# A change to a kernel

A Trainium2 kernel in raw Bass. Each change is traced through the code before it is run; then its result is given, and at the end why.

## The inputs

The reference program's inputs, by name, type and shape:

~~~text
x: float32 [6250, 64]
src: int32 [206250]
dst: int32 [206250]
edge_attr_32: float32 [206250, 32]
L0_gnn_W1: float32 [160, 64]
L0_gnn_b1: float32 [64]
L0_gnn_W2: float32 [64, 64]
L0_gnn_b2: float32 [64]
L0_gnn_Wa1: float32 [160, 64]
L0_gnn_ba1: float32 [64]
L0_gnn_Wa2: float32 [64, 1]
L0_gnn_ba2: float32 [1]
L0_gnn_Wu1: float32 [128, 64]
L0_gnn_bu1: float32 [64]
L0_gnn_Wu2: float32 [64, 64]
L0_gnn_bu2: float32 [64]
~~~

## The kernel

This version passes the check below. Parts that the changes do not touch are left out, as marked.

~~~python
import concourse.bass as bass
from concourse import mybir
from contextlib import ExitStack
F32 = mybir.dt.float32
BF16 = mybir.dt.bfloat16
I32 = mybir.dt.int32
ALU = mybir.AluOpType
ACT = mybir.ActivationFunctionType
AX = mybir.AxisListType
def build(nc, x, src, dst, ef, W1, b1, W2, b2, Wa1, ba1, Wa2, ba2, Wu1, bu1, Wu2, bu2, out):
    N, D = x.shape
    E, DE = ef.shape
    U = W2.shape[0]
    P = 128
    H2 = 2 * U
    TG = 20
    GE = TG * P
    NG = -(-E // GE)
    LAST = NG - 1
    TQ = 4
    NQ = TG // TQ
    TL = -(-(E - LAST * GE) // (TQ * P)) * TQ
    DUP = LAST * GE + TL * P - E
    WIN = P - DE
    NT = -(-N // P)
    NP = NT * P
    LT = N - (NT - 1) * P
    NBT = 4
    NB = NT // NBT
    NU = (NB + 2) // 2 * 2
    assert NT == NB * NBT + 1 and NU > NB and NU < LAST - 2 and H2 == P and DE * TQ == P and NG % 2 == 1 and NB % 2 == 0
    PIECES = [(0, NT // 3), (NT // 3, 2 * NT // 3), (2 * NT // 3, NT)]
    EPS = 1e-5
    LOW = -3.0e38
    p_tab = nc.dram_tensor("p_tab", (N, H2), F32).ap()
    q_tab = nc.dram_tensor("q_tab", (N, H2), F32).ap()
    ctx = ExitStack()
    with ctx:
        def sb(name, shape, dt=F32):
            return ctx.enter_context(nc.sbuf_tensor(name, shape, dt))
        def sem(name):
            return ctx.enter_context(nc.semaphore(name))
        def flat(t):
            return t[:].rearrange("p a b -> p (a b)")
        ident = sb("ident", [P, P])
        iota = sb("iota", [P, P])
        row_no = sb("row_no", [P, 1])
        ones = sb("ones", [P, P])
        tile0 = sb("tile0", [P, NT])
        mask = sb("mask", [P, TL])
        sel = sb("sel", [TG, TG, P], BF16)
        w_p = sb("w_p", [D, H2])
        w_q = sb("w_q", [D + 1, H2])
        wa2 = sb("wa2", [P, U])
        wa2h = sb("wa2h", [P, U])
        ba2c = sb("ba2c", [P, 1])
        w2e = sb("w2e", [U + 1, U])
        wu1h = sb("wu1h", [D + 1, U])
        wu1a = sb("wu1a", [U, U])
        wu2e = sb("wu2e", [U + 1, D])
        x_sb = sb("x_sb", [P, NT, D])
        hT = sb("hT", [D + 1, NU * NBT * P])
        stat = sb("stat", [P, 6, NT])
        first_i = sb("first_i", [1, NG], I32)
# ... lines 65 to 71 left out
        bad = sb("bad", [P, 3])
# ... lines 73 to 78 left out
        bad1 = sb("bad1", [1, 4])
        flag = sb("flag", [1, 1], I32)
# ... lines 81 to 95 left out
        gmax = sb("gmax", [1, 1])
        neg_max = sb("neg_max", [P, NG])
        fade = sb("fade", [P, 2])
        w = sb("w", [P, TG])
        wm = sb("wm", [P, TG])
        v = sb("v", [P, TG, U + 1])
        acc = sb("acc", [U + 1, NP])
        ref = sb("ref", [U + 1, NP])
        rows65 = U + 1
        zall = sb("zall", [P, 1])
        rz = sb("rz", [P, 1])
        su = sb("su", [U + 1, 2, NBT * P])
        h_p, h_q = (flat(z)[0:D + 1, k * NBT * P:(k + 2) * NBT * P].rearrange("p (a n) -> p a n", a=2) for k in (0, 2))
        pr, qr = (flat(th)[:, k * NBT * H2:(k + 2) * NBT * H2].rearrange("p (a t u) -> p a t u", a=2, t=NBT) for k in (0, 2))
        xc = flat(p_rows)[:, 0:NT * D].rearrange("p (t d) -> p t d", d=D)
        sq = flat(comb)[:, 0:NT * D].rearrange("p (t d) -> p t d", d=D)
        hn = flat(comb)[:, NT * D:(NT + 2 * NBT) * D].rearrange("p (a t d) -> p a t d", a=2, t=NBT)
        thu = flat(th)[0:U, 0:2 * NBT * P].rearrange("p (a n) -> p a n", a=2)
        y = flat(s2)[:, 0:2 * NBT * D].rearrange("p (a t d) -> p a t d", a=2, t=NBT)
        hot_g = flat(hot)[:, 0:TG * P].rearrange("p (t n) -> p t n", t=TG)
        bank = [ctx.enter_context(nc.psum_tensor(f"bank{i}", [P, 512], F32)) for i in range(6)]
        ps_prep = ctx.enter_context(nc.psum_tensor("ps_prep", [P, 1024], F32))
        ps_efT = ps_prep[:, 0:TG * DE]
        ps_relT = ps_prep[0:TG, TG * DE:TG * DE + P]
        ps_row = bank[0:2]
        ps_z = bank[2:4]
        ps_part = bank[4]
        ps_small = bank[5]
        ps_hT = bank[0:2]
        ps_p = bank[2:4]
        ps_q = [bank[4], ps_prep[:, 0:512]]
        ps_ww = bank[5]
        ps_u = bank[2:4]
        ps_y = [bank[4], ps_prep[:, 0:512]]
        (zeroed, ident_ok, const_ok, sel_ok, w_ld, w_ld2, first_ld, halved, low_ok, dve_step) = (
            sem(n) for n in ("zeroed", "ident_ok", "const_ok", "sel_ok", "w_ld", "w_ld2", "first_ld", "halved", "low_ok", "dve_step"))
        xc_ok, sq_ok, std_ok, ww_done, ww_ok, scale_ok = (
            sem(n) for n in ("xc_ok", "sq_ok", "std_ok", "ww_done", "ww_ok", "scale_ok"))
        x_ld = [sem(f"x_ld{h}") for h in range(len(PIECES))]
        (base_ok, baseB_done, baseB_ok, var_ok, rstd_ok, hn_ok, hT_done, hst_ok, hT_ok, p_done, p_ok, hq_ok, q_done, q_ok, uh_done, uh_ok) = (
            sem(n) for n in ("base_ok", "baseB_done", "baseB_ok", "var_ok", "rstd_ok", "hn_ok", "hT_done", "hst_ok", "hT_ok",
                             "p_done", "p_ok", "hq_ok", "q_done", "q_ok", "uh_done", "uh_ok"))
# ... lines 138 to 150 left out
        (bad_ok, badT_done, flag_ok) = (sem(n) for n in ("bad_ok", "badT_done", "flag_ok"))
# ... lines 152 to 162 left out
        def wait(eng, s, n):
            if not (isinstance(n, int) and n <= 0):
                eng.wait_ge(s, n)
# ... lines 166 to 178 left out
        def batches(eng, body):
            body(0, 0, NBT)
            body(1, 1, NBT)
            with eng.Fori(1, NB // 2 - 1) as pair:
                body(pair * 2, 0, NBT)
                body(pair * 2 + 1, 1, NBT)
            body(NB - 2, 0, NBT)
            body(NB - 1, 1, NBT)
            body(NB, 0, 1)
        def is_last(g):
            return isinstance(g, int) and g == LAST
        def following(g):
            return tuple(g + k if not isinstance(g, int) or g + k <= LAST else None for k in (1, 2))
        def tiles(g):
            return TL if is_last(g) else TG
        def edge0(g):
            return E - TL * P if is_last(g) else g * GE
        def per(a, g, n):
            return (g - a) * (n // 2) + n
        def stored(eng, st):
            eng.wait_ge(st[0], 16 * (NB // 2 + 1))
            eng.wait_ge(st[1], 16 * (NB // 2))
        def nodes_of(b, ahead):
            if not isinstance(b, int) or b + ahead < NB:
                return NBT
            return 1 if b + ahead == NB else 0
        def parts(t, q):
            return t[:, q * TQ:(q + 1) * TQ, :]
        def load_src(eng, g, a, s):
            e0, T = edge0(g), tiles(g)
            eng.dma_start(src_i[:, a, 0:T], src[bass.ds(e0, T * P)].rearrange("(p t) -> p t", t=T)).then_inc(s, 16)
        def load_edges(eng, g, a, s):
            e0, T = edge0(g), tiles(g)
            eng.dma_start(dst_i[:, a, 0:T], dst[bass.ds(e0, T * P)].rearrange("(p t) -> p t", t=T)).then_inc(s, 16)
            eng.dma_start(ef_sb[:, a, 0:T * DE], ef[bass.ds(e0, T * P), :].rearrange("(p t) f -> p (t f)", t=T)).then_inc(s, 16)
        x_t = x[0:(NT - 1) * P, :].rearrange("(t p) d -> p t d", p=P)
        p_t = p_tab[0:(NT - 1) * P, :].rearrange("(t p) d -> p t d", p=P)
        q_t = q_tab[0:(NT - 1) * P, :].rearrange("(t p) d -> p t d", p=P)
        out_t = out[0:(NT - 1) * P, :].rearrange("(t p) d -> p t d", p=P)
        WS = 16 * (2 * 2 + 9)
        block = ctx.enter_context(nc.Block())
        @block.sync
        def _(sp):
            for h, (t0, t1) in enumerate(PIECES):
                t1 = min(t1, NT - 1)
                sp.dma_start(x_sb[:, t0:t1, :], x_t[:, t0:t1, :]).then_inc(x_ld[h], 16)
            sp.wait_ge(zeroed, 1)
            sp.dma_start(x_sb[0:LT, NT - 1, :], x[(NT - 1) * P:N, :]).then_inc(x_ld[-1], 16)
            with nc.allow_non_contiguous_dma(reason="one dst of each group"):
                sp.dma_start(first_i[:, 0:LAST], dst[0:LAST * GE].rearrange("(a g e) -> a g e", a=1, e=GE)[:, :, 0]).then_inc(first_ld, 16)
            sp.dma_start(first_i[:, LAST:NG], dst[E - TL * P:E - TL * P + 1][None, :]).then_inc(first_ld, 16)
            for a in range(2):
                sp.dma_start(q_win[WIN:P, a, 0:U], W1[2 * D:2 * D + DE, :]).then_inc(w_ld2, 16)
                sp.dma_start(q_win[WIN:P, a, U:H2], Wa1[2 * D:2 * D + DE, :]).then_inc(w_ld2, 16)
            def load_group(g, a):
                wait(sp, prep_done, g - 1)
                load_edges(sp, g, a, ld[a])
                if not (isinstance(g, int) and g < 2):
                    sp.wait_ge(gath[a][NQ - 1], per(a, g - 2, 16 * TQ))
                load_src(sp, g, a, src_ld[a])
            load_group(0, 0)
            load_group(1, 1)
            sp.dma_start(wa2[:], Wa2.rearrange("a b -> b a").broadcast_to([P, U])).then_inc(w_ld2, 16)
            sp.dma_start(ba2c[:], ba2[None, :].broadcast_to([P, 1])).then_inc(w_ld2, 16)
            sp.dma_start(w2e[0:U, :], W2).then_inc(w_ld2, 16)
            sp.dma_start(w2e[U:U + 1, :], b2[None, :]).then_inc(w_ld2, 16)
            sp.dma_start(wu1h[0:D, :], Wu1[0:D, :]).then_inc(w_ld2, 16)
            sp.dma_start(wu1h[D:D + 1, :], bu1[None, :]).then_inc(w_ld2, 16)
            sp.dma_start(wu1a[:], Wu1[D:D + U, :]).then_inc(w_ld2, 16)
            sp.dma_start(wu2e[0:U, :], Wu2).then_inc(w_ld2, 16)
            sp.dma_start(wu2e[U:U + 1, :], bu2[None, :]).then_inc(w_ld2, 16)
            def store_rows(tab, tab_t, rows, rows_ok, st):
                def store(b, a, nt):
                    sp.wait_ge(rows_ok, b + 1)
                    if nt > 1:
                        sp.dma_start(tab_t[:, bass.ds(b * NBT, NBT), :], rows[:, a, :, :]).then_inc(st[a], 16)
                    else:
                        sp.dma_start(tab[(NT - 1) * P:N, :], rows[0:LT, a, 0, :]).then_inc(st[a], 16)
                return store
            batches(sp, store_rows(p_tab, p_t, pr, p_ok, p_st))
            batches(sp, store_rows(q_tab, q_t, qr, q_ok, q_st))
            groups(sp, lambda g, a: None if isinstance(g, int) and g < 2 else load_group(g, a))
            def store_out(b, a, nt):
                sp.wait_ge(y_ok, b + 1)
                if nt > 1:
                    sp.dma_start(out_t[:, bass.ds(b * NBT, NBT), :], y[:, a, :, :]).then_inc(out_st[a], 16)
                else:
                    sp.dma_start(out[(NT - 1) * P:N, :], y[0:LT, a, 0, :]).then_inc(out_st[a], 16)
            batches(sp, store_out)
            sp.wait_ge(out_st[0], 16 * (NB // 2 + 1))
            sp.wait_ge(out_st[1], 16 * (NB // 2))
        @block.gpsimd
        def _(pool):
            nc.gpsimd.memset(x_sb[:, NT - 1, :], 0.0).then_inc(zeroed, 1)
            nc.gpsimd.memset(ones[:], 1.0).then_inc(const_ok, 1)
            nc.gpsimd.memset(ident[:], 0.0).then_inc(zeroed, 1)
            nc.gpsimd.memset(mask[:], 0.0).then_inc(zeroed, 1)
            nc.gpsimd.iota(iota[:], [[1, P]], base=0, channel_multiplier=0, allow_small_or_imprecise_dtypes=True).then_inc(const_ok, 1)
            nc.gpsimd.iota(row_no[:], [[0, 1]], base=0, channel_multiplier=-1, allow_small_or_imprecise_dtypes=True).then_inc(const_ok, 1)
            pool.wait_ge(zeroed, 3)
            nc.gpsimd.affine_select(out=ident[:], in_=ident[:], compare_op=ALU.not_equal, fill=1.0,
                                    base=0, pattern=[[-1, P]], channel_multiplier=1).then_inc(ident_ok, 1)
            nc.gpsimd.affine_select(out=mask[:], in_=mask[:], compare_op=ALU.is_gt, fill=1.0,
                                    base=DUP, pattern=[[-1, TL]], channel_multiplier=-TL).then_inc(const_ok, 1)
            pool.wait_ge(ident_ok, 1)
            pool.wait_ge(const_ok, 4)
            nc.gpsimd.memset(h_q[D:D + 1, :, :], 1.0).then_inc(const_ok, 1)
            pool.wait_ge(const_ok, 5)
            nc.gpsimd.memset(hT[D:D + 1, 0:NP], 1.0).then_inc(const_ok, 1)
            pool.wait_ge(const_ok, 6)
            nc.gpsimd.memset(hT[:, NP:], 1.0).then_inc(const_ok, 1)
            pool.wait_ge(const_ok, 7)
            nc.gpsimd.memset(su[U:U + 1, :, :], 1.0).then_inc(const_ok, 1)
            pool.wait_ge(const_ok, 8)
            nc.gpsimd.memset(acc[:], 0.0).then_inc(low_ok, 1)
            nc.gpsimd.memset(ref[:], LOW).then_inc(low_ok, 1)
            stored(pool, p_st)
            def gather(g, a):
                pool.wait_ge(src_ld[a], per(a, g, 16))
                for q in range(tiles(g) // TQ):
                    if not (isinstance(g, int) and g < 2):
                        pool.wait_ge(z_ok, (g - 2) * NQ + q + 1)
                        pool.sem_inc(turn, 1)
                    for t in range(q * TQ, (q + 1) * TQ):
                        pool.indirect_dma_start(p_rows[:, a, t * H2:(t + 1) * H2], None, p_tab,
                                                bass.IndirectOffsetOnAxis(src_i[:, a, t:t + 1], 0)).then_inc(gath[a][q], 16)
            groups(pool, gather)
            stored(pool, q_st)
            pool.wait_ge(flag_ok, 1)
            misfit = pool.value_load(flag[0:1, 0:1], min_val=0, max_val=1)
            with pool.If(misfit == 1):
                nc.gpsimd.iota(tile0[:], [[P, NT]], base=0, channel_multiplier=0,
                               allow_small_or_imprecise_dtypes=True).then_inc(g_step, 1)
                def gather_all(g):
                    pool.wait_ge(g_start, g + 1)
                    load_src(pool, g, 0, g_ld)
                    load_edges(pool, g, 0, g_ld)
                    pool.wait_ge(g_ld, (g + 1) * 48)
                    pool.sem_inc(turn, 1)
                    for t in range(tiles(g)):
                        pool.indirect_dma_start(p_rows[:, 0, t * H2:(t + 1) * H2], None, p_tab,
                                                bass.IndirectOffsetOnAxis(src_i[:, 0, t:t + 1], 0)).then_inc(g_gath, 16)
                        pool.indirect_dma_start(p_rows[:, 1, t * H2:(t + 1) * H2], None, q_tab,
                                                bass.IndirectOffsetOnAxis(dst_i[:, 0, t:t + 1], 0)).then_inc(g_gath, 16)
                gather_all(0)
                with pool.Fori(1, LAST) as g:
                    gather_all(g)
                gather_all(LAST)
        @block.scalar
        def _(act):
            act.dma_start(w_p[:, 0:U], W1[0:D, :]).then_inc(w_ld, 16)
            act.dma_start(w_p[:, U:H2], Wa1[0:D, :]).then_inc(w_ld, 16)
            act.dma_start(w_q[0:D, 0:U], W1[D:2 * D, :]).then_inc(w_ld, 16)
            act.dma_start(w_q[0:D, U:H2], Wa1[D:2 * D, :]).then_inc(w_ld, 16)
            act.dma_start(w_q[D:D + 1, 0:U], b1[None, :]).then_inc(w_ld, 16)
            act.dma_start(w_q[D:D + 1, U:H2], ba1[None, :]).then_inc(w_ld, 16)
            for h, (t0, t1) in enumerate(PIECES):
                act.wait_ge(xc_ok, h + 1)
                nc.scalar.activation(sq[:, t0:t1, :], xc[:, t0:t1, :], ACT.Square).then_inc(sq_ok, 1)
            act.wait_ge(var_ok, len(PIECES))
            nc.scalar.activation(stat[:, 3, :], stat[:, 0, :], ACT.Sqrt).then_inc(std_ok, 1)
            def node_rows(b, a, nt):
                n = nt * P
                act.wait_ge(hT_done, b + 1)
                wait(act, p_done, b - 1)
                nc.scalar.activation(h_p[0:D, a, 0:n], ps_hT[a][0:D, 0:n], ACT.Relu).then_inc(hst_ok, 1)
                nc.scalar.activation(hT[0:D, bass.ds(b * NBT * P, n)], ps_hT[a][0:D, 0:n], ACT.Relu).then_inc(hT_ok, 1)
            batches(act, node_rows)
            def copy_h(b, a, nt):
                wait(act, q_done, b - 1)
                act.sem_inc(turn, 1)
                nc.scalar.activation(h_q[0:D, a, 0:nt * P], hT[0:D, bass.ds(b * NBT * P, nt * P)], ACT.Copy).then_inc(hq_ok, 1)
            act.wait_ge(hT_ok, NB + 1)
            batches(act, copy_h)
            def window(g, a):
                wait(act, z_done, (g - 1) * NQ)
                node = act.value_load(base_i[0:1, bass.ds(g, 1)], min_val=0, max_val=N - WIN)
                act.dma_start(q_win[0:WIN, a, :], q_tab[bass.ds(node, WIN), :]).then_inc(win_ld[a], 16)
            def copy_efT(dst_a, T):
                for j in range(TQ):
                    last = nc.scalar.copy(comb[WIN:P, dst_a, 0:T * P].rearrange("p (q j e) -> p q j e", j=TQ, e=P)[:, :, j, :],
                                          ps_prep[j * DE:(j + 1) * DE, 0:T * DE].rearrange("p (q e) -> p q e", e=P))
                return last
            def copy_relT(g, a):
                act.wait_ge(prep_done, g + 1)
                wait(act, row_done, g * NQ)
                nc.scalar.copy(relT[0:tiles(g), :], ps_relT[0:tiles(g), :]).then_inc(relT_ok, 1)
            def one_hots(g, a, qs):
                qs = [q for q in qs if q < tiles(g) // TQ]
                for q in qs:
                    bank_q = ps_row[(q + a) % 2][0:WIN, :]
                    act.wait_ge(row_done, g * NQ + q + 1)
                    nc.scalar.activation(bank_q, bank_q, ACT.Abs, bias=row_no[0:WIN, :]).then_inc(abs_ok, 1)
                for q in qs:
                    act.wait_ge(abs_ok, g * NQ + q + 1)
                    nc.scalar.activation(comb[0:WIN, a, q * 512:(q + 1) * 512], ps_row[(q + a) % 2][0:WIN, :], ACT.Relu,
                                         scale=-1.0, bias=ones[0:WIN, 0:1]).then_inc(comb_ok, 1)
# ... lines 376 to 384 left out
            def group(g, a, units=False):
                nxt, nxt2 = following(g)
                if nxt is not None:
                    window(nxt, 1 - a)
                for q in range(tiles(g) // TQ):
                    act.wait_ge(z_ok, g * NQ + q + 1)
                    nc.scalar.activation(parts(th, q), parts(z, q), ACT.Tanh, scale=0.5).then_inc(th_ok, 1)
                    if nxt is not None:
                        if q == 1:
                            copy_efT(1 - a, tiles(nxt)).then_inc(efT_ok, 1)
                        one_hots(nxt, 1 - a, {0: [0, 1], 2: [2], 4: [3, 4]}.get(q, []))
                act.wait_ge(negm_ok, g + 1)
                nm = neg_max[:, bass.ds(g, 1)]
                nc.scalar.activation(w[:, 0:tiles(g)], lgb[:, 0:tiles(g)], ACT.Exp, bias=nm).then_inc(w_ok, 1)
                if not (isinstance(g, int) and g == 0):
                    nc.scalar.activation(fade[:, a:a + 1], neg_max[:, bass.ds(g - 1, 1)], ACT.Exp, scale=-1.0, bias=nm).then_inc(w_ok, 1)
                else:
                    nc.scalar.activation(fade[:, a:a + 1], row_no[:], ACT.Exp).then_inc(w_ok, 1)
                if nxt2 is not None:
                    copy_relT(nxt2, a)
                if units:
                    act.wait_ge(uh_done, g + 1)
                    act.sem_inc(turn, 1)
                    nc.scalar.activation(hT[0:U, bass.ds(g * NBT * P, NBT * P)], ps_row[a][0:U, :], ACT.Copy).then_inc(uh_ok, 1)
            groups(act, group, early=lambda g, a: group(g, a, units=True))
            act.wait_ge(flag_ok, 1)
            misfit = act.value_load(flag[0:1, 0:1], min_val=0, max_val=1)
            with act.If(misfit == 1):
                def group_any(g):
                    act.wait_ge(g_prep, g + 1)
                    copy_efT(0, tiles(g)).then_inc(g_efT, 1)
                    for q in range(tiles(g) // TQ):
                        act.wait_ge(g_zok, g * NQ + q + 1)
                        nc.scalar.activation(parts(th, q), parts(z, q), ACT.Tanh, scale=0.5).then_inc(g_th, 1)
                    act.wait_ge(g_negm, g + 1)
                    nc.scalar.activation(w[:, 0:tiles(g)], lgb[:, 0:tiles(g)], ACT.Exp, bias=neg_max[:, 1:2]).then_inc(g_w, 1)
                    nc.scalar.activation(fade[:, 0:1], neg_max[:, 0:1], ACT.Exp, scale=-1.0, bias=neg_max[:, 1:2]).then_inc(g_w, 1)
# ... lines 422 to 426 left out
            def fade_ref(b, a, nt):
                c = bass.ds(b * NBT * P, nt * P)
                nc.scalar.activation(ref[:, c], ref[:, c], ACT.Exp, bias=last_neg[0:rows65, :]).then_inc(refx_ok, 1)
            def update(b, a, nt):
                n = nt * P
                if nodes_of(b, 2):
                    fade_ref(b + 2, a, nodes_of(b, 2))
                act.wait_ge(u_ok, b + 1)
                wait(act, su_ok, b - 1)
                act.sem_inc(turn, 1)
                nc.scalar.activation(thu[:, a, 0:n], hT[0:U, bass.ds(b * NBT * P, n)], ACT.Tanh, scale=0.5).then_inc(thu_ok, 1)
            for b in range(2):
                fade_ref(b, b % 2, NBT)
            batches(act, update)
        @block.tensor
        def _(pe):
            pe.wait_ge(ident_ok, 1)
            pe.wait_ge(w_ld, 96)
            def transpose_rows(b, a, nt):
                pe.wait_ge(hn_ok, b + 1)
                wait(pe, hT_ok, b - 1)
                pe.sem_inc(turn, 1)
                for t in range(NBT):
                    last = nc.tensor.transpose(ps_hT[a][0:D, t * P:(t + 1) * P], hn[:, a, t, :], ident[:])
                last.then_inc(hT_done, 1)
            def node_rows(b, a, nt):
                if nodes_of(b, 1):
                    transpose_rows(b + 1, 1 - a, nodes_of(b, 1))
                pe.wait_ge(hst_ok, b + 1)
                wait(pe, p_ok, b - 1)
                for t in range(nt):
                    last = nc.tensor.matmul(ps_p[a][:, t * H2:(t + 1) * H2], h_p[0:D, a, t * P:(t + 1) * P], w_p[:], start=True, stop=True)
                last.then_inc(p_done, 1)
            transpose_rows(0, 0, NBT)
            batches(pe, node_rows)
            pe.wait_ge(const_ok, 8)
            pe.wait_ge(base_ok, 1)
            nc.tensor.matmul(ps_small[:, 0:NG], ones[0:1, :], base_f[:], start=True, stop=True).then_inc(baseB_done, 1)
            pe.wait_ge(w_ld2, WS)
            def q_rows(b, a, nt):
                pe.wait_ge(hq_ok, b + 1)
                wait(pe, q_ok, b - 1)
                for t in range(nt):
                    last = nc.tensor.matmul(ps_q[a][:, t * H2:(t + 1) * H2], h_q[:, a, t * P:(t + 1) * P], w_q[:], start=True, stop=True)
                last.then_inc(q_done, 1)
            batches(pe, q_rows)
            pe.wait_ge(baseB_ok, 1)
            pe.wait_ge(sel_ok, 1)
            pe.wait_ge(hT_ok, NB + 1)
            pe.wait_ge(q_ok, NB + 1)
            pe.wait_ge(p_ok, NB + 1)
            pe.wait_ge(halved, 3)
            nc.tensor.transpose(ps_ww[0:U, 0:rows65], w2e[:], ident[0:rows65, 0:rows65]).then_inc(ww_done, 1)
            pe.wait_ge(ww_ok, 1)
            nc.tensor.matmul(ps_ww[0:rows65, 0:U], w2T[:], wu1a[:], start=True, stop=True).then_inc(ww_done, 1)
            pe.wait_ge(ww_ok, 2)
            def transpose_ef(a, T):
                for q in range(T // TQ):
                    last = nc.tensor.transpose(ps_prep[:, q * P:(q + 1) * P], ef_sb[:, a, q * P:(q + 1) * P], ident[:])
                return last
            def prepare(g, a):
                pe.wait_ge(rel_ok, g + 1)
                pe.wait_ge(ld[a], per(a, g, 32))
                wait(pe, efT_ok, g)
                pe.sem_inc(turn, 1)
                transpose_ef(a, tiles(g))
                nc.tensor.transpose(ps_relT[0:tiles(g), :], rel[:, a, 0:tiles(g)], ident[:]).then_inc(prep_done, 1)
            def spread(g, a, qs):
                T = tiles(g)
                for q in [q for q in qs if q < T // TQ]:
                    if q == 0:
                        pe.wait_ge(relT_ok, g + 1)
                    wait(pe, comb_ok, g * NQ + q - 1)
                    pe.sem_inc(turn, 1)
                    for t in range(q * TQ, (q + 1) * TQ):
                        last = nc.tensor.matmul(ps_row[(q + a) % 2][:, (t % TQ) * P:(t % TQ + 1) * P], sel[0:T, t, :], relT[0:T, :], start=True, stop=True)
                    last.then_inc(row_done, 1)
            prepare(0, 0)
            for qs in ([0, 1], [2, 3], [4]):
                spread(0, 0, qs)
            prepare(1, 1)
            def zmm(g, a, q):
                if q == 0:
                    pe.wait_ge(efT_ok, g + 1)
                    pe.wait_ge(win_ld[a], per(a, g, 16))
                wait(pe, z_ok, g * NQ + q - 1)
                pe.wait_ge(comb_ok, g * NQ + q + 1)
                for t in range(q * TQ, (q + 1) * TQ):
                    last = nc.tensor.matmul(ps_z[(q + a) % 2][:, (t % TQ) * H2:(t % TQ + 1) * H2], comb[:, a, t * P:(t + 1) * P], q_win[:, a, :],
                                            start=True, stop=True)
                last.then_inc(z_done, 1)
            def sums(g, a, t0, t1):
                T = tiles(g)
                for t in range(t0, min(t1, T)):
                    last = nc.tensor.matmul(ps_part[0:rows65, 0:WIN], v[:, t, :], hot[:, a, t * WIN:(t + 1) * WIN], start=(t == 0), stop=(t == T - 1))
                    if t == T - 1:
                        last.then_inc(part_done, 1)
            def group(g, a, units=False):
                nxt, nxt2 = following(g)
                if nxt is not None:
                    spread(nxt, 1 - a, [2])
                    zmm(g, a, 4)
                    spread(nxt, 1 - a, [3])
                    zmm(nxt, 1 - a, 0)
                    spread(nxt, 1 - a, [4])
                    zmm(nxt, 1 - a, 1)
                    if units:
                        pe.wait_ge(comb_ok, g * NQ + NQ + 4)
                        nc.tensor.matmul(ps_row[a][0:U, :], wu1h[:], hT[:, bass.ds(g * NBT * P, NBT * P)], start=True, stop=True).then_inc(uh_done, 1)
                else:
                    pe.wait_ge(bad_ok, 1)
                    nc.tensor.transpose(ps_small[0:1, P:2 * P], bad[:, 2:3], ident[:]).then_inc(badT_done, 1)
                pe.wait_ge(pmax_ok, g + 1)
                nc.tensor.transpose(ps_small[0:1, 0:P], pmax[:], ident[:]).then_inc(maxT_done, 1)
                pe.wait_ge(gmax_ok, g + 1)
                nc.tensor.matmul(ps_small[:, 0:1], ones[0:1, :], gmax[:], start=True, stop=True).then_inc(maxB_done, 1)
                if nxt2 is not None:
                    prepare(nxt2, a)
                if nxt is not None:
                    zmm(nxt, 1 - a, 2)
                if units:
                    pe.wait_ge(uh_ok, g + 1)
                if nxt2 is not None:
                    spread(nxt2, a, [0, 1])
                pe.wait_ge(v_ok, g + 1)
                pe.wait_ge(hot_ok, 2 * g + 2)
                wait(pe, acc_ok, g)
                sums(g, a, 0, TG // 2)
                if nxt is not None and tiles(nxt) > 3 * TQ:
                    zmm(nxt, 1 - a, 3)
                sums(g, a, TG // 2, TG)
# ... lines 558 to 562 left out
            groups(pe, group, early=lambda g, a: group(g, a, units=True))
            pe.wait_ge(flag_ok, 1)
            misfit = pe.value_load(flag[0:1, 0:1], min_val=0, max_val=1)
            with pe.If(misfit == 1):
                def group_any(g):
                    pe.wait_ge(g_ld, (g + 1) * 48)
                    pe.sem_inc(turn, 1)
                    T = tiles(g)
                    transpose_ef(0, T).then_inc(g_prep, 1)
                    pe.wait_ge(g_efT, g + 1)
                    for q in range(T // TQ):
                        wait(pe, g_zok, g * NQ + q - 1)
                        pe.sem_inc(turn, 1)
                        for t in range(q * TQ, (q + 1) * TQ):
                            last = nc.tensor.matmul(ps_z[q % 2][:, (t % TQ) * H2:(t % TQ + 1) * H2], comb[WIN:P, 0, t * P:(t + 1) * P], q_win[WIN:P, 0, :],
                                                    start=True, stop=True)
                        last.then_inc(g_z, 1)
                    pe.wait_ge(g_pmax, g + 1)
                    nc.tensor.transpose(ps_small[0:1, 0:P], pmax[:], ident[:]).then_inc(g_maxT, 1)
                    pe.wait_ge(g_gmax, g + 1)
                    nc.tensor.matmul(ps_small[:, 0:1], ones[0:1, :], gmax[:], start=True, stop=True).then_inc(g_maxB, 1)
                    pe.wait_ge(g_v, g + 1)
                    def tile_sums(i):
                        pe.wait_ge(g_hot, i + 1)
                        for t in range(T):
                            last = nc.tensor.matmul(ps_part[0:rows65, 0:P], v[:, t, :], hot_g[:, t, :], start=(t == 0), stop=(t == T - 1))
                        last.then_inc(g_part, 1)
                    pe.sem_inc(turn, 1)
                    with pe.Fori(0, NT) as i:
# ... lines 592 to 596 left out
            pe.wait_ge(sums_ok, 1)
            nc.tensor.matmul(ps_small[:, 0:1], ones[:], zp[:], start=True, stop=True).then_inc(zall_done, 1)
            pe.wait_ge(scale_ok, 1)
            def aggregate(b, a, nt):
                pe.wait_ge(scaled_ok, b + 1)
                wait(pe, u_ok, b - 1)
                nc.tensor.matmul(ps_u[a][0:U, 0:nt * P], wws[:], acc[:, bass.ds(b * NBT * P, nt * P)], start=True, stop=True).then_inc(u_done, 1)
            def update(b, a, nt):
                if nodes_of(b, 2):
                    aggregate(b + 2, a, nodes_of(b, 2))
                pe.wait_ge(su_ok, b + 1)
                wait(pe, y_ok, b - 1)
                for t in range(nt):
                    last = nc.tensor.matmul(ps_y[a][:, t * D:(t + 1) * D], su[:, a, t * P:(t + 1) * P], wu2e[:], start=True, stop=True)
                last.then_inc(y_done, 1)
            aggregate(0, 0, NBT)
            aggregate(1, 1, NBT)
            batches(pe, update)
        @block.vector
        def _(dve):
            steps = [0]
            def chain(ins):
                steps[0] += 1
                ins.then_inc(dve_step, 1)
                dve.wait_ge(dve_step, steps[0])
            for h, (t0, t1) in enumerate(PIECES):
                ts, big = slice(t0, t1), [P, t1 - t0, D]
                dve.wait_ge(x_ld[h], 32 if t1 == NT else 16)
                chain(nc.vector.tensor_reduce(stat[:, 0, ts], x_sb[:, ts, :], AX.X, ALU.add))
                chain(nc.vector.tensor_scalar(stat[:, 1, ts], stat[:, 0, ts], 1.0 / D, None, ALU.mult))
# ... lines 627 to 636 left out
            chain(nc.vector.tensor_tensor(t2, t1, inv, ALU.mult))
            chain(nc.vector.tensor_scalar(t1, t2, -0.5, 1.5, ALU.mult, ALU.add))
            nc.vector.tensor_tensor(stat[:, 5, :], inv, t1, ALU.mult).then_inc(rstd_ok, 1)
            def normalise(b, a, nt):
                wait(dve, hT_done, b - 1)
                ts = bass.ds(b * NBT, nt)
                nc.vector.tensor_tensor(hn[:, a, 0:nt, :], xc[:, ts, :], stat[:, 5, ts].unsqueeze(2).broadcast_to([P, nt, D]), ALU.mult).then_inc(hn_ok, 1)
            def node_rows(b, a, nt):
                if nodes_of(b, 2):
                    normalise(b + 2, a, nodes_of(b, 2))
                dve.wait_ge(p_done, b + 1)
                wait(dve, p_st[a], 8 * (b - a))
                nc.vector.tensor_copy(pr[:, a, 0:nt, :], ps_p[a][:, 0:nt * H2]).then_inc(p_ok, 1)
            dve.wait_ge(rstd_ok, 1)
            normalise(0, 0, NBT)
            normalise(1, 1, NBT)
            batches(dve, node_rows)
            dve.wait_ge(first_ld, 32)
            chain(nc.vector.tensor_copy(first_f[:], first_i[:]))
            chain(nc.vector.tensor_scalar(base_f[:], first_f[:], float(N - WIN), None, ALU.min))
            nc.vector.tensor_copy(base_i[:], base_f[:]).then_inc(base_ok, 1)
            chain(nc.vector.tensor_tensor(back[:, 0:LAST], base_f[:, 0:LAST], base_f[:, 1:NG], ALU.subtract))
            chain(nc.vector.tensor_reduce(bad1[:, 0:1], back[:, 0:LAST], AX.X, ALU.max))
            dve.wait_ge(ident_ok, 1)
            nc.vector.tensor_copy(sel[:], ident[0:TG, 0:TG].unsqueeze(2).broadcast_to([TG, TG, P])).then_inc(sel_ok, 1)
            dve.wait_ge(baseB_done, 1)
            nc.vector.tensor_copy(base[:], ps_small[:, 0:NG]).then_inc(baseB_ok, 1)
            def q_rows(b, a, nt):
                dve.wait_ge(q_done, b + 1)
                wait(dve, q_st[a], 8 * (b - a))
                nc.vector.tensor_copy(qr[:, a, 0:nt, :], ps_q[a][:, 0:nt * H2]).then_inc(q_ok, 1)
            batches(dve, q_rows)
            dve.wait_ge(w_ld2, WS)
# ... lines 670 to 680 left out
            def window(g, a):
                dve.wait_ge(ld[a], per(a, g, 32))
                T = tiles(g)
                nc.vector.tensor_scalar(rel[:, a, 0:T], dst_i[:, a, 0:T], base[:, bass.ds(g, 1)], None, ALU.subtract).then_inc(rel_ok, 1)
                dve.wait_ge(rel_ok, g + 1)
                nc.vector.tensor_reduce(rel_hi[:, bass.ds(g, 1)], rel[:, a, 0:T], AX.X, ALU.max).then_inc(ext_ok, 1)
                nc.vector.tensor_reduce(rel_lo[:, bass.ds(g, 1)], rel[:, a, 0:T], AX.X, ALU.min).then_inc(ext_ok, 1)
            def one_hots(g, a, k):
                T = tiles(g)
                t0, n = k * (T // 2), T // 2
                nc.vector.tensor_tensor(hot[:, a, t0 * WIN:(t0 + n) * WIN].rearrange("p (t n) -> p t n", t=n),
                                        iota[:, 0:WIN].unsqueeze(1).broadcast_to([P, n, WIN]),
                                        rel[:, a, t0:t0 + n].unsqueeze(2).broadcast_to([P, n, WIN]), ALU.is_equal).then_inc(hot_ok, 1)
            def add_part(g, a):
                node = dve.value_load(base_i[0:1, bass.ds(g, 1)], min_val=0, max_val=N - WIN)
                dve.wait_ge(part_done, g + 1)
                win = acc[:, bass.ds(node, WIN)]
                nc.vector.scalar_tensor_tensor(win, win, fade[0:rows65, a:a + 1], ps_part[0:rows65, 0:WIN], ALU.mult, ALU.add).then_inc(acc_ok, 1)
                nc.vector.tensor_scalar(ref[:, bass.ds(node, WIN)], ones[0:rows65, 0:WIN], neg_max[0:rows65, bass.ds(g, 1)], -1.0, ALU.mult, ALU.mult).then_inc(ref_ok, 1)
                nc.vector.scalar_tensor_tensor(zp[:], zp[:], fade[:, a:a + 1], wsum[:, a:a + 1], ALU.mult, ALU.add).then_inc(ref_ok, 1)
            def silu_logits(q, th_sem, th_count, s_sem, base_count):
                dve.wait_ge(th_sem, th_count)
                nc.vector.scalar_tensor_tensor(parts(s2, q), parts(th, q), 1.0, parts(z, q), ALU.add, ALU.mult).then_inc(s_sem, 1)
                dve.wait_ge(s_sem, base_count + 1)
                nc.vector.tensor_tensor(parts(z, q)[:, :, U:H2], parts(s2, q)[:, :, U:H2], wa2h[:].unsqueeze(1).broadcast_to([P, TQ, U]), ALU.mult).then_inc(s_sem, 1)
                dve.wait_ge(s_sem, base_count + 2)
                nc.vector.tensor_reduce(lg[:, q * TQ:(q + 1) * TQ], parts(z, q)[:, :, U:H2], AX.X, ALU.add).then_inc(s_sem, 1)
            def weigh(ws, T, a):
                nc.vector.tensor_reduce(wsum[:, a:a + 1], ws[:, 0:T], AX.X, ALU.add)
                nc.vector.tensor_copy(v[:, 0:T, U:U + 1], ws[:, 0:T].unsqueeze(2))
                return nc.vector.tensor_tensor(v[:, 0:T, 0:U], s2[:, 0:T, 0:U], ws[:, 0:T].unsqueeze(2).broadcast_to([P, T, U]), ALU.mult)
# ... lines 712 to 716 left out
            def add_rows(g, a, q):
                dve.wait_ge(z_done, g * NQ + q + 1)
                dve.wait_ge(gath[a][q], per(a, g, 16 * TQ))
                nc.vector.tensor_tensor(parts(z, q), ps_z[(q + a) % 2][:].rearrange("p (t u) -> p t u", t=TQ),
                                        p_rows[:, a, q * 512:(q + 1) * 512].rearrange("p (t u) -> p t u", t=TQ), ALU.add).then_inc(z_ok, 1)
            def group(g, a):
                nxt, nxt2 = following(g)
                first = isinstance(g, int) and g == 0
                T = tiles(g)
                for q in range(T // TQ):
                    if q + 1 < T // TQ:
                        add_rows(g, a, q + 1)
                    if q == (2 if nxt2 is not None else 0):
                        if nxt2 is not None:
                            window(nxt2, a)
                        elif nxt is None:
                            dve.wait_ge(ext_ok, 2 * NG)
                            chain(nc.vector.tensor_reduce(bad[:, 0:1], rel_hi[:], AX.X, ALU.max))
                            chain(nc.vector.tensor_reduce(bad[:, 1:2], rel_lo[:], AX.X, ALU.min))
                            chain(nc.vector.tensor_scalar(bad[:, 0:1], bad[:, 0:1], float(1 - WIN), None, ALU.add))
                            nc.vector.scalar_tensor_tensor(bad[:, 2:3], bad[:, 1:2], -1.0, bad[:, 0:1], ALU.mult, ALU.max).then_inc(bad_ok, 1)
                    if q == 0:
                        wait(dve, v_ok, g)
                    silu_logits(q, th_ok, g * NQ + q + 1, s_ok, (g * NQ + q) * 3)
                    if q == 1 and not first:
                        add_part(g - 1, 1 - a)
                    if q == 1:
                        if nxt is None:
                            dve.wait_ge(badT_done, 1)
                            chain(nc.vector.tensor_reduce(bad1[:, 1:2], ps_small[0:1, P:2 * P], AX.X, ALU.max))
                            chain(nc.vector.tensor_tensor(bad1[:, 2:3], bad1[:, 1:2], bad1[:, 0:1], ALU.max))
                            nc.vector.tensor_scalar(flag[:], bad1[:, 2:3], 0.0, None, ALU.is_gt).then_inc(flag_ok, 1)
                dve.wait_ge(s_ok, (g * NQ + T // TQ) * 3)
                nc.vector.tensor_scalar(lgb[:, 0:T], lg[:, 0:T], ba2c[:], None, ALU.add).then_inc(lg_ok, 1)
                dve.wait_ge(lg_ok, g + 1)
                nc.vector.tensor_reduce(pmax[:], lgb[:, 0:T], AX.X, ALU.max).then_inc(pmax_ok, 1)
                if nxt is not None:
                    one_hots(nxt, 1 - a, 0)
                dve.wait_ge(maxT_done, g + 1)
                nc.vector.tensor_reduce(gmax[:], ps_small[0:1, 0:P], AX.X, ALU.max).then_inc(gmax_ok, 1)
                if nxt is not None:
                    add_rows(nxt, 1 - a, 0)
                dve.wait_ge(maxB_done, g + 1)
                nm = neg_max[:, bass.ds(g, 1)]
                if first:
                    nc.vector.tensor_scalar(nm, ps_small[:, 0:1], -1.0, None, ALU.mult).then_inc(negm_ok, 1)
                else:
                    nc.vector.scalar_tensor_tensor(nm, ps_small[:, 0:1], -1.0, neg_max[:, bass.ds(g - 1, 1)], ALU.mult, ALU.min).then_inc(negm_ok, 1)
                if nxt is not None:
                    one_hots(nxt, 1 - a, 1)
                dve.wait_ge(w_ok, 2 * g + 2)
                ws = w
                if nxt is None:
                    nc.vector.tensor_tensor(wm[:, 0:T], w[:, 0:T], mask[:], ALU.mult).then_inc(wm_ok, 1)
                    dve.wait_ge(wm_ok, 1)
                    ws = wm
                weigh(ws, T, a).then_inc(v_ok, 1)
            add_rows(0, 0, 0)
            groups(dve, group)
            add_part(LAST, 0)
            dve.wait_ge(ref_ok, 2 * NG)
            nc.vector.tensor_copy(last_neg[:], neg_max[:, LAST:NG]).then_inc(low_ok, 1)
            misfit = dve.value_load(flag[0:1, 0:1], min_val=0, max_val=1)
            with dve.If(misfit == 1):
# ... lines 781 to 786 left out
                def group_any(g):
                    nc.vector.memset(bad[:, 0:1], 0.0).then_inc(g_start, 1)
                    k = [0]
                    per_group = NQ + 6
                    T = tiles(g)
                    def link(ins):
                        k[0] += 1
                        ins.then_inc(g_dve, 1)
                        dve.wait_ge(g_dve, g * per_group + k[0])
                    dve.wait_ge(g_gath, g * 32 * TG + 32 * T)
                    for q in range(T // TQ):
                        rows = p_rows[:, :, q * 512:(q + 1) * 512].rearrange("p a (t u) -> p a t u", t=TQ)
                        dve.wait_ge(g_z, g * NQ + q + 1)
                        link(nc.vector.tensor_tensor(parts(s2, q), ps_z[q % 2][:].rearrange("p (t u) -> p t u", t=TQ), rows[:, 0], ALU.add))
                        nc.vector.tensor_tensor(parts(z, q), parts(s2, q), rows[:, 1], ALU.add).then_inc(g_zok, 1)
                        silu_logits(q, g_th, g * NQ + q + 1, g_silu, (g * NQ + q) * 3)
                    dve.wait_ge(g_silu, (g * NQ + T // TQ) * 3)
                    link(nc.vector.tensor_scalar(lgb[:, 0:T], lg[:, 0:T], ba2c[:], None, ALU.add))
                    nc.vector.tensor_reduce(pmax[:], lgb[:, 0:T], AX.X, ALU.max).then_inc(g_pmax, 1)
                    dve.wait_ge(g_maxT, g + 1)
                    nc.vector.tensor_reduce(gmax[:], ps_small[0:1, 0:P], AX.X, ALU.max).then_inc(g_gmax, 1)
                    dve.wait_ge(g_maxB, g + 1)
                    nc.vector.scalar_tensor_tensor(neg_max[:, 1:2], ps_small[:, 0:1], -1.0, neg_max[:, 0:1], ALU.mult, ALU.min).then_inc(g_negm, 1)
                    dve.wait_ge(g_w, 2 * g + 2)
                    link(nc.vector.tensor_copy(neg_max[:, 0:1], neg_max[:, 1:2]))
# ... lines 812 to 823 left out
                    def tile_sums(i, count):
                        nc.vector.tensor_scalar(rel[:, 1, 0:T], rel[:, 0, 0:T], tile0[:, bass.ds(i, 1)], None, ALU.subtract).then_inc(g_rel, 1)
                        dve.wait_ge(g_rel, count + 1)
                        nc.vector.tensor_tensor(hot_g[:, 0:T, :], iota[:].unsqueeze(1).broadcast_to([P, T, P]),
                                                rel[:, 1, 0:T].unsqueeze(2).broadcast_to([P, T, P]), ALU.is_equal).then_inc(g_hot, 1)
                        dve.wait_ge(g_part, count + 1)
                        cols = acc[:, bass.ds(i * P, P)]
                        nc.vector.tensor_tensor(cols, cols, ps_part[0:rows65, 0:P], ALU.add).then_inc(g_acc, 1)
                        dve.wait_ge(g_acc, count + 1)
                    dve.sem_inc(turn, 1)
# ... lines 834 to 850 left out
            def rescale(b, a, nt):
                dve.wait_ge(refx_ok, b + 1)
                c = bass.ds(b * NBT * P, nt * P)
                nc.vector.tensor_tensor(acc[:, c], acc[:, c], ref[:, c], ALU.mult).then_inc(scaled_ok, 1)
            def whole_u(b, a, nt):
                dve.wait_ge(u_done, b + 1)
                c = bass.ds(b * NBT * P, nt * P)
                nc.vector.tensor_tensor(hT[0:U, c], hT[0:U, c], ps_u[a][0:U, 0:nt * P], ALU.add).then_inc(u_ok, 1)
            def whole_y(b, a, nt):
                dve.wait_ge(y_done, b + 1)
                wait(dve, out_st[a], 8 * (b - a))
                nc.vector.tensor_tensor(y[:, a, 0:nt, :], ps_y[a][:, 0:nt * D].rearrange("p (t d) -> p t d", t=nt),
                                        x_sb[:, bass.ds(b * NBT, nt), :], ALU.add).then_inc(y_ok, 1)
# ... lines 864 to 879 left out
_INS = ["x", "src", "dst", "edge_attr_32"] + ["L0_gnn_" + n for n in
        ("W1", "b1", "W2", "b2", "Wa1", "ba1", "Wa2", "ba2", "Wu1", "bu1", "Wu2", "bu2")]
def kernel(**inputs):
# ... lines 883 to 887 left out
    for name in _INS:
        a = np.ascontiguousarray(inputs[name])
        arrays[name] = a
        args.append(nc.dram_tensor(name, a.shape, mybir.dt.from_np(a.dtype), kind="ExternalInput").ap())
    args.append(nc.dram_tensor("out", inputs["x"].shape, F32, kind="ExternalOutput").ap())
# ... lines 893 to 896 left out
~~~

## The check

Each version is built for the chip and then run in the instruction-level simulator with its race detector on. The run must end, and the outputs must be finite and agree with the reference within bounds. A version can fail by a data race, a semaphore race, a deadlock, NaN or inf, wrong values, a read of memory that it has not written, or a refusal by the build. The simulator fills memory that was never written with NaN and refuses most reads of bytes that still belong to an earlier tile.

## Change 1, to the kernel above

~~~diff
--- before.py
+++ after.py
@@ -28,7 +28,7 @@
     NBT = 4
     NB = NT // NBT
     NU = (NB + 2) // 2 * 2
-    assert NT == NB * NBT + 1 and NU > NB and NU < LAST - 2 and H2 == P and DE * TQ == P and NG % 2 == 1 and NB % 2 == 0
+    assert NT == NB * NBT + 1 and NU > NB and NU < LAST - 2 and H2 == P and 2 * D == P and NBT % 2 == 0 and DE * TQ == P and NG % 2 == 1 and NB % 2 == 0
     PIECES = [(0, NT // 3), (NT // 3, 2 * NT // 3), (2 * NT // 3, NT)]
     EPS = 1e-5
     LOW = -3.0e38
@@ -49,7 +49,7 @@
         tile0 = sb("tile0", [P, NT])
         mask = sb("mask", [P, TL])
         sel = sb("sel", [TG, TG, P], BF16)
-        w_p = sb("w_p", [D, H2])
+        w_p = sb("w_p", [P, H2])
         w_q = sb("w_q", [D + 1, H2])
         wa2 = sb("wa2", [P, U])
         wa2h = sb("wa2h", [P, U])
@@ -105,7 +105,8 @@
         zall = sb("zall", [P, 1])
         rz = sb("rz", [P, 1])
         su = sb("su", [U + 1, 2, NBT * P])
-        h_p, h_q = (flat(z)[0:D + 1, k * NBT * P:(k + 2) * NBT * P].rearrange("p (a n) -> p a n", a=2) for k in (0, 2))
+        h_p = flat(z)[:, 0:NBT * P].rearrange("p (a n) -> p a n", a=2)
+        h_q = flat(z)[0:D + 1, 2 * NBT * P:4 * NBT * P].rearrange("p (a n) -> p a n", a=2)
         pr, qr = (flat(th)[:, k * NBT * H2:(k + 2) * NBT * H2].rearrange("p (a t u) -> p a t u", a=2, t=NBT) for k in (0, 2))
         xc = flat(p_rows)[:, 0:NT * D].rearrange("p (t d) -> p t d", d=D)
         sq = flat(comb)[:, 0:NT * D].rearrange("p (t d) -> p t d", d=D)
@@ -326,8 +327,9 @@
                 gather_all(LAST)
         @block.scalar
         def _(act):
-            act.dma_start(w_p[:, 0:U], W1[0:D, :]).then_inc(w_ld, 16)
-            act.dma_start(w_p[:, U:H2], Wa1[0:D, :]).then_inc(w_ld, 16)
+            for j in range(2):
+                act.dma_start(w_p[j * D:(j + 1) * D, 0:U], W1[0:D, :]).then_inc(w_ld, 16)
+                act.dma_start(w_p[j * D:(j + 1) * D, U:H2], Wa1[0:D, :]).then_inc(w_ld, 16)
             act.dma_start(w_q[0:D, 0:U], W1[D:2 * D, :]).then_inc(w_ld, 16)
             act.dma_start(w_q[0:D, U:H2], Wa1[D:2 * D, :]).then_inc(w_ld, 16)
             act.dma_start(w_q[D:D + 1, 0:U], b1[None, :]).then_inc(w_ld, 16)
@@ -338,11 +340,18 @@
             act.wait_ge(var_ok, len(PIECES))
             nc.scalar.activation(stat[:, 3, :], stat[:, 0, :], ACT.Sqrt).then_inc(std_ok, 1)
             def node_rows(b, a, nt):
-                n = nt * P
+                n = -(-nt // 2) * P
                 act.wait_ge(hT_done, b + 1)
                 wait(act, p_done, b - 1)
-                nc.scalar.activation(h_p[0:D, a, 0:n], ps_hT[a][0:D, 0:n], ACT.Relu).then_inc(hst_ok, 1)
-                nc.scalar.activation(hT[0:D, bass.ds(b * NBT * P, n)], ps_hT[a][0:D, 0:n], ACT.Relu).then_inc(hT_ok, 1)
+                nc.scalar.activation(h_p[:, a, 0:n], ps_hT[a][:, 0:n], ACT.Relu).then_inc(hst_ok, 1)
+                cols = hT[0:D, bass.ds(b * NBT * P, nt * P)]
+                if nt > 1:
+                    cols = cols.rearrange("p (k j n) -> p k j n", j=2, n=P)
+                    nc.scalar.activation(cols[:, :, 1, :], ps_hT[a][D:P, 0:n].rearrange("p (k n) -> p k n", n=P), ACT.Relu)
+                    cols = cols[:, :, 0, :]
+                    nc.scalar.activation(cols, ps_hT[a][0:D, 0:n].rearrange("p (k n) -> p k n", n=P), ACT.Relu).then_inc(hT_ok, 1)
+                else:
+                    nc.scalar.activation(cols, ps_hT[a][0:D, 0:n], ACT.Relu).then_inc(hT_ok, 1)
             batches(act, node_rows)
             def copy_h(b, a, nt):
                 wait(act, q_done, b - 1)
@@ -441,13 +450,14 @@
         @block.tensor
         def _(pe):
             pe.wait_ge(ident_ok, 1)
-            pe.wait_ge(w_ld, 96)
+            pe.wait_ge(w_ld, 128)
             def transpose_rows(b, a, nt):
                 pe.wait_ge(hn_ok, b + 1)
                 wait(pe, hT_ok, b - 1)
                 pe.sem_inc(turn, 1)
-                for t in range(NBT):
-                    last = nc.tensor.transpose(ps_hT[a][0:D, t * P:(t + 1) * P], hn[:, a, t, :], ident[:])
+                for k in range(-(-nt // 2)):
+                    pair = hn[:, a, 2 * k:2 * k + 2, :].rearrange("p t d -> p (t d)")
+                    last = nc.tensor.transpose(ps_hT[a][:, k * P:(k + 1) * P], pair, ident[:])
                 last.then_inc(hT_done, 1)
             def node_rows(b, a, nt):
                 if nodes_of(b, 1):
@@ -455,7 +465,8 @@
                 pe.wait_ge(hst_ok, b + 1)
                 wait(pe, p_ok, b - 1)
                 for t in range(nt):
-                    last = nc.tensor.matmul(ps_p[a][:, t * H2:(t + 1) * H2], h_p[0:D, a, t * P:(t + 1) * P], w_p[:], start=True, stop=True)
+                    k, rows = t // 2, slice(t % 2 * D, (t % 2 + 1) * D)
+                    last = nc.tensor.matmul(ps_p[a][:, t * H2:(t + 1) * H2], h_p[rows, a, k * P:(k + 1) * P], w_p[rows, :], start=True, stop=True)
                 last.then_inc(p_done, 1)
             transpose_rows(0, 0, NBT)
             batches(pe, node_rows)
@@ -524,6 +535,9 @@
             def group(g, a, units=False):
                 nxt, nxt2 = following(g)
                 if nxt is not None:
+                    if nxt2 is None:
+                        pe.wait_ge(bad_ok, 1)
+                        nc.tensor.transpose(ps_small[0:1, P:2 * P], bad[:, 2:3], ident[:]).then_inc(badT_done, 1)
                     spread(nxt, 1 - a, [2])
                     zmm(g, a, 4)
                     spread(nxt, 1 - a, [3])
@@ -533,9 +547,6 @@
                     if units:
                         pe.wait_ge(comb_ok, g * NQ + NQ + 4)
                         nc.tensor.matmul(ps_row[a][0:U, :], wu1h[:], hT[:, bass.ds(g * NBT * P, NBT * P)], start=True, stop=True).then_inc(uh_done, 1)
-                else:
-                    pe.wait_ge(bad_ok, 1)
-                    nc.tensor.transpose(ps_small[0:1, P:2 * P], bad[:, 2:3], ident[:]).then_inc(badT_done, 1)
                 pe.wait_ge(pmax_ok, g + 1)
                 nc.tensor.transpose(ps_small[0:1, 0:P], pmax[:], ident[:]).then_inc(maxT_done, 1)
                 pe.wait_ge(gmax_ok, g + 1)
@@ -729,7 +740,7 @@
                     if q == (2 if nxt2 is not None else 0):
                         if nxt2 is not None:
                             window(nxt2, a)
-                        elif nxt is None:
+                        elif nxt is not None:
                             dve.wait_ge(ext_ok, 2 * NG)
                             chain(nc.vector.tensor_reduce(bad[:, 0:1], rel_hi[:], AX.X, ALU.max))
                             chain(nc.vector.tensor_reduce(bad[:, 1:2], rel_lo[:], AX.X, ALU.min))
@@ -740,12 +751,11 @@
                     silu_logits(q, th_ok, g * NQ + q + 1, s_ok, (g * NQ + q) * 3)
                     if q == 1 and not first:
                         add_part(g - 1, 1 - a)
-                    if q == 1:
-                        if nxt is None:
-                            dve.wait_ge(badT_done, 1)
-                            chain(nc.vector.tensor_reduce(bad1[:, 1:2], ps_small[0:1, P:2 * P], AX.X, ALU.max))
-                            chain(nc.vector.tensor_tensor(bad1[:, 2:3], bad1[:, 1:2], bad1[:, 0:1], ALU.max))
-                            nc.vector.tensor_scalar(flag[:], bad1[:, 2:3], 0.0, None, ALU.is_gt).then_inc(flag_ok, 1)
+                    if q == NQ - 1 and nxt is not None and nxt2 is None:
+                        dve.wait_ge(badT_done, 1)
+                        chain(nc.vector.tensor_reduce(bad1[:, 1:2], ps_small[0:1, P:2 * P], AX.X, ALU.max))
+                        chain(nc.vector.tensor_tensor(bad1[:, 2:3], bad1[:, 1:2], bad1[:, 0:1], ALU.max))
+                        nc.vector.tensor_scalar(flag[:], bad1[:, 2:3], 0.0, None, ALU.is_gt).then_inc(flag_ok, 1)
                 dve.wait_ge(s_ok, (g * NQ + T // TQ) * 3)
                 nc.vector.tensor_scalar(lgb[:, 0:T], lg[:, 0:T], ba2c[:], None, ALU.add).then_inc(lg_ok, 1)
                 dve.wait_ge(lg_ok, g + 1)
~~~

### Trace

1. Hunks, in order.
- Assert: adds `2 * D == P`, `NBT % 2 == 0`; D = 64, U = 64.
- `w_p` grows to [128, 128].
- `h_p` becomes all 128 partitions of `flat(z)`, columns 0:512, 256 per slot; `h_q` stays at columns 1024:2048.
- ScalarE: four DMAs into `w_p`, all on `w_ld`.
- ScalarE `node_rows`: n = 256 (nt = 4) or 128 (nt = 1); one Relu into `h_p`, two into `hT` (one for nt = 1); reads `ps_hT[a]` (bank 0/1) on 128 partitions.
- PE: `w_ld` wait 128; paired transposes of `hn` into `ps_hT[a]`.
- PE `node_rows`: matmuls on partitions 0:64 or 64:128 into `ps_p[a]` (bank 2/3).
- PE `group`: the transpose of `bad[:, 2:3]` into `ps_small` (bank 5) moves from group LAST to the start of group LAST-1.
- DVE: the `bad` chain moves to group LAST-1, q = 0; the `flag` chain to group LAST-1, q = 4.

2. Weights. ScalarE issues 4 + 4 DMAs, 8 × 16 = 128, which equals the new wait. Both halves of `w_p` are loaded before any matmul.

3. Does the paired transpose read unwritten `hn`? `normalise` writes `hn[:, a, 0:nt, :]`. For b = 0, 1 and middle batches nt = 4, k = 0, 1, pairs (0,1), (2,3), each 128 contiguous floats; output [128, 128] at columns 0:128 and 128:256. For b = NB, nt = 1, a = 0: k = 0 reads tiles 0 and 1; tile 1 holds batch NB-2's values, written under the same name by DVE earlier. Finite and initialised. `hn_ok >= b + 1` and `wait(dve, hT_done, b - 1)` are unchanged, and `hT_done` still rises once a batch.

4. Layout. Partitions 0:64 of column block k hold tile 2k, partitions 64:128 tile 2k+1. `cols[:, k, 1, :]` is `hT` column (2k+1)·128, fed from `[D:P]`; `cols[:, k, 0, :]` from `[0:D]`. Correct. The matmul for t takes k = t // 2 and rows by t % 2: t = 3 reads `h_p[64:128, a, 128:256]` against `w_p[64:128]`, tile 3. For nt = 1 only rows 0:64 are used. The activation from partitions 64:128 to 0:64 starts both operands on a multiple of 32, with 64 partitions each; the Trainium skill does not say whether ScalarE may shift so; `copy_efT` shifts 32 partitions, a smaller case. This stays a small risk of refusal.

5. The new Relu without an increment. It reads bank a; PE overwrites that bank after `wait(pe, hT_ok, b - 1)`, raised by the following activation. The Trainium skill, "PSUM — Partial Sum Buffer", states that the ScalarE queue is strict FIFO; the increment sits on the last instruction, on the same engine. Its write to `hT` is read by `copy_h` after `act.wait_ge(hT_ok, NB + 1)`. The two writes to `hT` cover disjoint columns. `h_p` reuse is held by `wait(act, p_done, b - 1)`; readers by `hst_ok`. The new partitions 65:128 of `z` are next written by `add_rows`, after `z_done`, which follows all these matmuls on PE.

6. The four matmuls into `ps_p[a]`. t = 0: rows 0:64, columns 0:128. t = 1: rows 64:128, columns 128:256. t = 2: rows 0:64, columns 256:384. t = 3: rows 64:128, columns 384:512. All write one bank, all 128 partitions. The Trainium skill, "TensorE: Matmul & The Clock Gate", says the row tile follows the operands' start partition and that matmuls in distinct row groups run concurrently. So t = 0 is row tile 0 and t = 1 row tile 64. The Trainium skill, "PSUM — Partial Sum Buffer", says different row tiles may not access one bank at the same time, software must synchronise them, and such writes raise the collision error. Is anything between them? The loop `for t in range(nt)` has no wait; only `last.then_inc(p_done, 1)` follows. Disjoint columns do not help, since the guard is per bank and quadrant. Before the change all four used rows 0:64. This is a PSUM bank conflict on every schedule, first at b = 0 between t = 0 and t = 1.

7. The moved `bad` chain, waits. At g = LAST-1, `nxt2` is None, so q = 0 enters the `elif`; this needs a static g, which `groups` decides, and `groups` is left out. `ext_ok >= 2 * NG` needs window(LAST), issued in group LAST-2 at q = 2 through `window(nxt2, a)`: earlier in the DVE stream, so the wait is met. PE waits `bad_ok` at the start of group LAST-1. DVE reaches it after `add_rows(g, a, 1)`, needing `z_done >= g*NQ + 2`, that is `zmm(nxt, 1 - a, 1)` of PE's group LAST-2. No cycle. At q = 4 DVE waits `badT_done`, raised long before. At g = LAST neither chain runs; each semaphore rises once.

8. Bank 5 around the moved transpose. Previous user: DVE's read of `ps_small[:, 0:1]` for `nm` in group LAST-2, which precedes `weigh(...).then_inc(v_ok, 1)`; PE passed `v_ok >= g + 1` in that group, and `bad_ok` comes later still. Next PE write: the `pmax` transpose after `pmax_ok >= g + 1`. DVE raises it after the `flag` chain, whose read of `ps_small[0:1, P:2 * P]` is completed by `chain`. That closes the read against the write. `bad1[:, 0:1]` was written in the prologue.

9. Earlier `flag_ok`. Pool waits on it after `groups(pool, gather)`, then in the misfit branch waits `g_start` from DVE after its groups. ScalarE and PE wait after their groups. DVE's own `value_load` of `flag` has no wait on `flag_ok`, but comes after many later DVE semaphore waits such as `ref_ok >= 2 * NG`. The last gather needs `z_ok` of group LAST-2 only, unaffected.

10. Weighing. Counts, layouts and the moved chains hold. The one fault is step 6: matmuls from row tiles 0 and 64 write one PSUM bank with no wait between them, certain on every schedule and met in the first node batch. A refusal of the partition-shifting activation would come earlier but rests on no stated rule. Values would be right if the simulator ignores the row-tile overlap, so a pass remains possible. The forecast is a reported bank conflict on `ps_p[0]`.

Verdict before the run: it fails with a data race (chance of passing: 35 in 100).

### Result

The version failed with a data race.

~~~text
PsumBankConflict: PSUM bank conflict (core 0): PE WRITE(bank2) and the earlier PE WRITE(bank2) both use PSUM bank 2, partitions 0-31, and nothing orders them: the earlier instruction is PE instruction #5 and engine PE is only synchronized with PE instructions through #2. PSUM collision: two Tensor Engine matmuls from different row tiles (stationary operands at SBUF partitions 0 and 64, tiling mode 64x128) write the same PSUM bank quadrant (partitions 0-127 and 0-127) without ordering. The PE array runs different row tiles of one tiling mode concurrently; on trn2 this is NRT error 1004 (PSUM_COLLISION) at 4 or more fp32 columns per matmul and silently wrong sums at 1-2 columns.
Prior Instruction I-2122 :  PE Matmult wait:S[hst_ok]>=1 out=[dt.float32@bank2_set:[[512, 128], [1, 128]]] in=[dt.float32@w_p_set:[[128, 64], [1, 128]], dt.float32@z_set:[[2560, 64], [1, 128]]] start_tensor_calc=True stop_tensor_calc=True tile_size=(64, 128) tile_position=(0, 0) 
Current Instruction I-2123 :  PE Matmult out=[dt.float32@bank2_set+128:[[512, 128], [1, 128]]] in=[dt.float32@w_p_set+8192:[[128, 64], [1, 128]], dt.float32@z_set+163840:[[2560, 64], [1, 128]]] start_tensor_calc=True stop_tensor_calc=True tile_size=(64, 128) tile_position=(64, 0) 
~~~

## Trying a fix

Step 6 already found this fault: instructions I-2122 and I-2123 are the t = 0 and t = 1 matmuls into `ps_p[0]` (bank 2), at stationary partitions 0 and 64. PE is synchronised with itself only through #2, before #5. One wait between the two row tiles of each batch is missing.

~~~diff
--- before.py
+++ after.py
@@ -134,4 +134,5 @@
             sem(n) for n in ("xc_ok", "sq_ok", "std_ok", "ww_done", "ww_ok", "scale_ok"))
         x_ld = [sem(f"x_ld{h}") for h in range(len(PIECES))]
+        p_even = sem("p_even")
         (base_ok, baseB_done, baseB_ok, var_ok, rstd_ok, hn_ok, hT_done, hst_ok, hT_ok, p_done, p_ok, hq_ok, q_done, q_ok, uh_done, uh_ok) = (
             sem(n) for n in ("base_ok", "baseB_done", "baseB_ok", "var_ok", "rstd_ok", "hn_ok", "hT_done", "hst_ok", "hT_ok",
@@ -465,8 +466,12 @@
                 pe.wait_ge(hst_ok, b + 1)
                 wait(pe, p_ok, b - 1)
-                for t in range(nt):
-                    k, rows = t // 2, slice(t % 2 * D, (t % 2 + 1) * D)
-                    last = nc.tensor.matmul(ps_p[a][:, t * H2:(t + 1) * H2], h_p[rows, a, k * P:(k + 1) * P], w_p[rows, :], start=True, stop=True)
-                last.then_inc(p_done, 1)
+                for j in range(min(nt, 2)):
+                    if j == 1:
+                        pe.wait_ge(p_even, b + 1)
+                    rows = slice(j * D, (j + 1) * D)
+                    for t in range(j, nt, 2):
+                        k = t // 2
+                        last = nc.tensor.matmul(ps_p[a][:, t * H2:(t + 1) * H2], h_p[rows, a, k * P:(k + 1) * P], w_p[rows, :], start=True, stop=True)
+                    last.then_inc(p_even if j == 0 and nt > 1 else p_done, 1)
             transpose_rows(0, 0, NBT)
             batches(pe, node_rows)
~~~

Tiles 0 and 2 now finish before tiles 1 and 3 start, because `p_even` rises once per full batch on the second matmul and PE waits for b + 1. `p_done` still rises once per batch, the single-tile batch included, and `p_ok` orders the bank's next use. One semaphore is added. The remaining risks are a fault this one hid, such as the partition-shifting Relu or the moved `bad` chain. They weigh less than the closed conflict. Chance of passing: 83 in 100.

The patched version passed the check.

The run confirms that waiting on `p_even` between the row tiles orders the writes, and that no later fault in the check was hidden; the patched version was not run on a chip. It cures the fault. Within each full batch it gives up the overlap of the two row tiles that separate banks would allow. The single-tile batch has one row tile and needs no wait.

## Why change 1 failed

The rule that decides the case is in the Trainium skill, "PSUM — Partial Sum Buffer": different row tiles may not use one bank at once, and software must synchronise them. In the original kernel all matmuls of a batch read `h_p[0:D, ...]`, a single row tile, so they never mixed. A chip would be harmed too: the same page reports the collision from 4 fp32 columns per matmul, and these write 128.

The trace in hindsight. Step 6 decided it and holds, for the pair t = 0 and t = 1 of b = 0. One remark in step 4 is false if read as a distance: `copy_efT` moves blocks of 32 partitions from starts 0, 32, 64 and 96 to start 96, so it is a smaller case in width only, and its longest shift of 96 partitions exceeds the new Relu's 64.

The first result settles step 10's doubt: the simulator checks row-tile overlap. Step 4's doubt is settled for the check, which accepted the Relu from `ps_hT[a][D:P, 0:n]` into `hT[0:D, ...]`; the patched version keeps it, and keeps the moved `bad` and `flag` chains. On a chip that shift is not run.

Step 7 rested on the left-out `groups` for a static g at LAST-1, and said so. Step 9 closed DVE's read of `flag` on later waits, not on `flag_ok`.

To carry over. When a change packs tiles into separate partition ranges so that matmuls run from different row tiles, such as operands that start at partitions 0 and 64, list the PSUM bank that each matmul writes. Row tiles of one tiling mode that write the same PSUM quadrants each need their own bank, or a wait or an explicit drain between them; disjoint columns of one bank are not enough.
